# A change to a kernel

A Trainium2 kernel in raw Bass. Each change is traced through the code before it is run; then its result is given, and at the end why.

## The inputs

From the reference program:

~~~python
kernel_name = 'mk_gnn_preln_d4_gnn_r64_4d29ee'
~~~

The reference program's inputs, by name, type and shape:

~~~text
x: float32 [100000, 64]
src: int32 [50000]
dst: int32 [50000]
edge_type_8: int32 [50000]
edge_weight: float32 [50000]
L0_gnn_W_self0: float32 [64, 64]
L0_gnn_W_neigh0: float32 [64, 64]
L0_gnn_b0: float32 [64]
L0_gnn_W_self1: float32 [64, 64]
L0_gnn_W_neigh1: float32 [64, 64]
L0_gnn_b1: float32 [64]
L2_gnn_weight: float32 [8, 64, 64]
L2_gnn_self_loop_w: float32 [64, 64]
~~~

## The kernel

This version passes the check below. Parts that the changes do not touch are left out, as marked.

~~~python
import concourse.bass as bass
import numpy as np
from concourse import mybir
from contextlib import ExitStack
N, D, E, REL = 100000, 64, 50000, 8
C, K, U = 4, 3, 4
BLK, CAP, W = 128 * C, 128 * K, C * D
NB = -(-N // BLK)
NROWS = (NB + 1) * BLK
T = -(-E // 128)
CH = 14
T = -(-T // (2 * CH)) * 2 * CH
LEAD = 8
SMAX = NB + E // CAP
ITERS = -(-SMAX // U)
SROOM = ITERS * U + -(-LEAD // U) * U
J = -(-SROOM // 128)
PW = 5
TRASH = SROOM * CAP
TROWS = TRASH + 256
PC = 16
NP = NB * BLK // (128 * PC)
EPS = 1e-5
ROUND = float(3 << 22)
fp32, i32, bf16 = mybir.dt.float32, mybir.dt.int32, mybir.dt.bfloat16
ALU, ACT, AX = mybir.AluOpType, mybir.ActivationFunctionType, mybir.AxisListType
assert TROWS * PW % 128 == 0 and NB * BLK % (128 * PC) == 0 and 128 * T - E <= 256 and NB + 1 >= 128
def tensors(nc, ctx):
    def sb(name, shape, dt=fp32):
        return ctx.enter_context(nc.sbuf_tensor(name, shape, dt))
    def ps(name, shape):
        return ctx.enter_context(nc.psum_tensor(name, shape, fp32))
    sems = []
    def clear():
        nc.clear_and_free_semaphores(sems)
        nc.all_engine_barrier()
    ctx.callback(clear)
    def sem(name):
        sems.append(nc.alloc_semaphore(name))
        return sems[-1]
    return sb, ps, sem
def place_edges(nc, io, keepers):
    with ExitStack() as ctx:
        sb, ps, sem = tensors(nc, ctx)
        iota, ident, eps = keepers["iota"], keepers["ident"], keepers["eps"]
# ... lines 46 to 48 left out
        pidx = sb("pidx", [128, J])
# ... lines 50 to 52 left out
        tmp_i = sb("tmp_i", [128, 3, T], i32)
        blk = [sb(f"blk{a}", [128, T]) for a in range(2)]
        load = [sb(f"load{a}", [128, T, PW]) for a in range(2)]
        cur = [sb(f"cur{a}", [128, NB + 1]) for a in range(2)]
        pos = [sb(f"pos{a}", [128, T]) for a in range(2)]
        junk = [sb(f"junk{a}", [128, NB + 1]) for a in range(2)]
        nst, start = sb("nst", [128, NB]), sb("start", [128, NB])
        scan = [sb(f"scan{k}", [128, NB]) for k in range(2)]
        cols = sb("cols", [128, 3, J])
        diag = sb("diag", [128, 3 * J, 128])
        it_i = sb("it_i", [128, 1], i32)
        nothing = sb("nothing", [128, TROWS * PW // 128])
        ring_load = sb("ring_load", [128, 2, CH, PW])
        ring_pos = sb("ring_pos", [128, 2, CH], i32)
        px, pc_, psq, ph = (sb(n, [128, 2, PC, D]) for n in ("px", "pxc", "psq", "ph"))
        pst = sb("pst", [128, 2, 4, PC])
        tot = [ps(f"tot{a}", [128, 512]) for a in range(2)]
        rows = [ps(f"rows{k}", [128, 512]) for k in range(J)]
        iota_made, loaded, filled = sem("iota_made"), sem("edges_loaded"), sem("tables_filled")
        fill_made, order = sem("fill_made"), sem("vector_order")
        hist, hist_done = [sem(f"hist{a}") for a in range(2)], sem("hist_done")
        tot_done, diag_done, rows_done = sem("tot_done"), sem("diag_done"), sem("rows_done")
        ranked = [sem(f"ranked{a}") for a in range(2)]
        ring_made, ring_sent = [sem(f"ring_made{k}") for k in range(2)], [sem(f"ring_sent{k}") for k in range(2)]
        slot_taken = sem("slot_taken")
        x_in = [sem(f"x_in{k}") for k in range(2)]
        h_out = [sem(f"h_out{k}") for k in range(2)]
        centred, squared, varied, rooted, normed, pord = (sem(n) for n in ("centred", "squared", "varied", "rooted", "normed", "norm_order"))
        block = ctx.enter_context(nc.Block())
        x_v = io["x"][0:NP * PC * 128, :].rearrange("(b p c) d -> b p (c d)", p=128, c=PC)
        h_v = io["H0"][0:NP * PC * 128, :].rearrange("(b p c) d -> b p (c d)", p=128, c=PC)
        @block.sync
        def _(sp):
            for raw_t, name in zip((*raw, typ, wgt), ("dst", "src", "etype", "ew")):
                sp.dma_start(raw_t[:, :], io[name].rearrange("(p t) -> p t", t=T)).then_inc(loaded, 16)
            sp.wait_ge(fill_made, 2)
            for a in range(2):
                sp.dma_start(io["tab"][a].rearrange("(p r) w -> p (r w)", p=128), nothing[:, :]).then_inc(filled, 16)
            def load_x(b, u, n):
                sp.dma_start(px[:, u, :, :].rearrange("p c d -> p (c d)"), x_v[b, :, :]).then_inc(x_in[u], 16)
            for b in range(2):
                load_x(b, b, 0)
            for b in range(2, NP):
                sp.wait_ge(centred, b - 1)
                load_x(b, b % 2, 0)
        @block.gpsimd
        def _(pool):
            nc.gpsimd.iota(iota_i[:, :], pattern=[[1, NB + 1]], base=0, channel_multiplier=0).then_inc(iota_made, 1)
            nc.gpsimd.iota(pidx_i[:, :], pattern=[[128, J]], base=0, channel_multiplier=1).then_inc(iota_made, 1)
            nc.gpsimd.memset(nothing[:, :], 0.0).then_inc(fill_made, 1)
            pool.wait_ge(fill_made, 1)
            nc.gpsimd.memset(nothing[:, :].rearrange("p (r w) -> p r w", w=PW)[:, :, 1:2], 1.0).then_inc(fill_made, 1)
            pool.wait_ge(filled, 32)
            def scatter(a, i):
                for u in range(2):
                    n = (T // (2 * CH)) * a + i
                    pool.wait_ge(ranked[a], (2 * i + u + 1) * CH)
                    pool.sem_inc(slot_taken, 1)
                    until(pool, ring_sent[u], n * 16 * CH)
                    nc.gpsimd.tensor_copy(ring_load[:, u, :, :].bitcast(i32),
                                          load[a][:, bass.ds((2 * i + u) * CH, CH), :].bitcast(i32)).then_inc(ring_made[u], 1)
                    nc.gpsimd.tensor_copy(ring_pos[:, u, :], pos[a][:, bass.ds((2 * i + u) * CH, CH)]).then_inc(ring_made[u], 1)
                    pool.wait_ge(ring_made[u], n * 2 + 2)
                    pool.sem_inc(slot_taken, 1)
                    for c in range(CH):
                        nc.gpsimd.indirect_dma_start(
                            out=io["tab"][a], out_offset=bass.IndirectOffsetOnAxis(ap=ring_pos[:, u, c:c + 1], axis=0),
                            in_=ring_load[:, u, c, :], in_offset=None).then_inc(ring_sent[u], 16)
            scatter(0, 0)
            for a in range(2):
                with pool.Fori(1 - a, T // (2 * CH)) as i:
                    scatter(a, i)
            for u in range(2):
                pool.wait_ge(ring_sent[u], 2 * (T // (2 * CH)) * 16 * CH)
        @block.tensor
        def _(pe):
            for a in range(2):
                pe.wait_ge(hist_done, a + 1)
                nc.tensor.matmul(tot[a][:, 0:NB + 1], ones[:, 0:128], cur[a][:, :], start=True, stop=True)
                nc.tensor.matmul(tot[a][:, 256:256 + NB + 1], tri[:, :], cur[a][:, :], start=True, stop=True).then_inc(tot_done, 1)
                pe.wait_ge(diag_done, a + 1)
                for f in range(3):
                    for j in range(J):
                        mm = nc.tensor.matmul(rows[j][:, f * 128:(f + 1) * 128], ones[:, 0:128], diag[:, f * J + j, :], start=True, stop=True)
                mm.then_inc(rows_done, 1)
        @block.scalar
        def _(act):
            for b in range(NP):
                u = b % 2
                act.wait_ge(centred, b + 1)
                if b >= 2:
                    act.wait_ge(varied, b - 1)
                nc.scalar.activation(psq[:, u, :, :], pc_[:, u, :, :], ACT.Square).then_inc(squared, 1)
                act.wait_ge(varied, b + 1)
                nc.scalar.activation(pst[:, u, 2, :], pst[:, u, 1, :], ACT.Sqrt, bias=eps[:, :], scale=1.0 / D).then_inc(rooted, 1)
                act.wait_ge(normed, b + 1)
                act.dma_start(h_v[b, :, :], ph[:, u, :, :].rearrange("p c d -> p (c d)")).then_inc(h_out[u], 16)
            for u in range(2):
                act.wait_ge(h_out[u], 16 * len(range(u, NP, 2)))
        @block.vector
        def _(dve):
            count = [0]
            def link(ins):
                count[0] += 1
                ins.then_inc(order, 1)
                dve.wait_ge(order, count[0])
            v = nc.vector
            v.memset(ones[:, :], 1.0)
            v.memset(eps[:, :], EPS)
            for a in range(2):
                v.memset(cur[a][:, :], 0.0).then_inc(hist[a], 1)
            dve.wait_ge(iota_made, 2)
            v.tensor_copy(iota[:, :], iota_i[:, :])
            link(v.tensor_copy(pidx[:, :], pidx_i[:, :]))
            v.tensor_scalar(tri[:, :], iota[:, 0:128], pidx[:, 0:1], None, ALU.is_gt)
            v.tensor_scalar(ident[:, :], iota[:, 0:128], pidx[:, 0:1], None, ALU.is_equal)
            dve.wait_ge(loaded, 64)
            for a in range(2):
                v.tensor_scalar(tmp_i[:, 0, :], raw[a][:, :], BLK.bit_length() - 1, None, ALU.logical_shift_right)
                v.tensor_scalar(tmp_i[:, 1, :], raw[a][:, :], C.bit_length() - 1, 127, ALU.logical_shift_right, ALU.bitwise_and)
                link(v.tensor_scalar(tmp_i[:, 2, :], raw[a][:, :], C - 1, None, ALU.bitwise_and))
                v.tensor_copy(blk[a][:, :], tmp_i[:, 0, :])
                v.tensor_copy(load[a][:, :, 0].bitcast(i32), raw[1 - a][:, :])
                v.tensor_scalar(load[a][:, :, 1], tmp_i[:, 1, :], -1.0, None, ALU.mult)
                v.tensor_copy(load[a][:, :, 2], tmp_i[:, 2, :])
                v.tensor_copy(load[a][:, :, 3], typ[:, :])
                link(v.tensor_copy(load[a][:, :, 4], wgt[:, :]))
            def tally(a, col, seen):
                dve.wait_ge(hist[a], seen + 1)
                v.scalar_tensor_tensor(out=cur[a][:, :], in0=iota[:, :], scalar=blk[a][:, bass.ds(col, 1)], in1=cur[a][:, :],
                                       op0=ALU.is_equal, op1=ALU.add).then_inc(hist[a], 1)
            def rank(a, col):
                dve.wait_ge(hist[a], T + 1 + col)
                v.scalar_tensor_tensor(out=junk[a][:, :], in0=iota[:, :], scalar=blk[a][:, bass.ds(col, 1)], in1=cur[a][:, :],
                                       op0=ALU.is_equal, op1=ALU.mult, accum_out=pos[a][:, bass.ds(col, 1)]).then_inc(ranked[a], 1)
            def starts(a):
                dve.wait_ge(tot_done, a + 1)
                link(v.tensor_scalar(nst[:, :], tot[a][:, 0:NB], 1.0 / CAP, 0.5 - 0.5 / CAP, ALU.mult, ALU.add))
                link(v.tensor_scalar(nst[:, :], nst[:, :], ROUND, ROUND, ALU.add, ALU.subtract))
                link(v.tensor_scalar(nst[:, :], nst[:, :], 1.0, None, ALU.max))
                link(v.tensor_copy(scan[0][:, :], nst[:, :]))
                s, k = 1, 0
                while s < NB:
                    v.tensor_copy(scan[1 - k][:, 0:s], scan[k][:, 0:s])
                    link(v.tensor_tensor(scan[1 - k][:, s:NB], scan[k][:, s:NB], scan[k][:, 0:NB - s], ALU.add))
                    s, k = 2 * s, 1 - k
                end = scan[k]
                link(v.tensor_tensor(start[:, :], end[:, :], nst[:, :], ALU.subtract))
                link(v.tensor_scalar(cur[a][:, 0:NB], start[:, :], float(CAP), None, ALU.mult))
                v.tensor_tensor(cur[a][:, 0:NB], cur[a][:, 0:NB], tot[a][:, 256:256 + NB], ALU.add)
                v.tensor_scalar(cur[a][:, NB:NB + 1], tot[a][:, 256 + NB:257 + NB], float(TRASH), None, ALU.add)
                for j in range(J):
                    for f, (row, op) in enumerate(((start, ALU.is_le), (start, ALU.is_equal), (end, ALU.is_equal))):
                        if f == 2:
                            link(v.tensor_scalar(pst[:, 0, 0, j:j + 1], pidx[:, j:j + 1], 1.0, None, ALU.add))
                        link(v.scalar_tensor_tensor(out=junk[0][:, 0:NB], in0=row[:, :], scalar=(pst[:, 0, 0, j:j + 1] if f == 2 else pidx[:, j:j + 1]),
                                                    in1=ones[:, 0:NB], op0=op, op1=ALU.mult, accum_out=cols[:, f, j:j + 1]))
                link(v.tensor_scalar(cols[:, 1, :], cols[:, 1, :], -1.0, 1.0, ALU.mult, ALU.add))
                link(v.tensor_scalar(cols[:, 0, :], cols[:, 0, :], 1.0, None, ALU.subtract))
                link(v.scalar_tensor_tensor(out=cols[:, 2, :], in0=cols[:, 0, :], scalar=float(-NB), in1=cols[:, 2, :], op0=ALU.add, op1=ALU.mult))
                link(v.tensor_scalar(cols[:, 2, :], cols[:, 2, :], float(NB), None, ALU.add))
                if a == 1:
                    dve.wait_ge(rows_done, 1)
                for f in range(3):
                    for j in range(J):
                        dg = v.tensor_scalar(diag[:, f * J + j, :], ident[:, :], cols[:, f, j:j + 1], None, ALU.mult)
                        if (f, j) == (2, J - 1):
                            dg.then_inc(diag_done, 1)
                link(v.tensor_copy(it_i[:, :], end[:, NB - 1:NB]))
                link(v.tensor_scalar(it_i[:, :], it_i[:, :], U - 1, None, ALU.add))
                link(v.tensor_scalar(iters[a][:, :], it_i[:, :], U.bit_length() - 1, None, ALU.logical_shift_right))
                dve.wait_ge(rows_done, a + 1)
                for j in range(J):
                    v.tensor_copy(ids[a][:, 0, j * 128:(j + 1) * 128], rows[j][:, 0:128])
                    v.tensor_copy(keep[a][:, j * 128:(j + 1) * 128], rows[j][:, 128:256])
                    v.tensor_scalar(fresh[a][:, j * 128:(j + 1) * 128], rows[j][:, 128:256], -1.0, 1.0, ALU.mult, ALU.add)
                    link(v.tensor_copy(ids[a][:, 1, j * 128:(j + 1) * 128], rows[j][:, 256:384]))
            with dve.Fori(0, T // CH) as i:
                for c in range(CH):
                    tally(0, i * CH + c, i * CH + c)
            dve.wait_ge(hist[0], T + 1)
            link(v.memset(junk[0][:, :], 0.0))
            v.memset(junk[1][:, :], 0.0).then_inc(hist_done, 1)
            starts(0)
            with dve.Fori(0, T // CH) as i:
                for c in range(CH):
                    col = i * CH + c
                    rank(0, col)
                    tally(1, col, col)
                    tally(0, col, T + col)
            dve.wait_ge(hist[1], T + 1)
            link(v.memset(junk[0][:, :], 0.0))
            v.memset(junk[1][:, :], 0.0).then_inc(hist_done, 1)
            starts(1)
            with dve.Fori(0, T // CH) as i:
                for c in range(CH):
                    col = i * CH + c
                    rank(1, col)
                    tally(1, col, T + col)
            n = 0
            def nl(ins):
                nonlocal n
                n += 1
                ins.then_inc(pord, 1)
                dve.wait_ge(pord, n)
            def last(b):
                u = b % 2
                dve.wait_ge(rooted, b + 1)
                nl(v.reciprocal(pst[:, u, 3, :], pst[:, u, 2, :]))
                if b >= 2:
                    dve.wait_ge(h_out[u], 16 * (b // 2))
                v.scalar_tensor_tensor(out=ph[:, u, :, :], in0=pc_[:, u, :, :], scalar=0.0,
                                       in1=pst[:, u, 3, :].unsqueeze(2).to_broadcast([128, PC, D]), op0=ALU.max, op1=ALU.mult).then_inc(normed, 1)
            for b in range(NP):
                u = b % 2
                dve.wait_ge(x_in[u], 16 * (b // 2 + 1))
                nl(v.tensor_reduce(pst[:, u, 0, :], px[:, u, :, :], AX.X, ALU.add))
                nl(v.tensor_scalar(pst[:, u, 0, :], pst[:, u, 0, :], -1.0 / D, None, ALU.mult))
                if b >= 2:
                    dve.wait_ge(normed, b - 1)
                v.tensor_tensor(pc_[:, u, :, :], px[:, u, :, :], pst[:, u, 0, :].unsqueeze(2).to_broadcast([128, PC, D]), ALU.add).then_inc(centred, 1)
                if b >= 1:
                    last(b - 1)
                dve.wait_ge(squared, b + 1)
                v.tensor_reduce(pst[:, u, 1, :], psq[:, u, :, :], AX.X, ALU.add).then_inc(varied, 1)
            last(NP - 1)
def until(eng, sem, count):
    if not (isinstance(count, int) and count <= 0):
        eng.wait_ge(sem, count)
def phase(nc, io, keepers, tag, a, rows_of, h_of, x_of, weights, bias, x_to, h_to,
          degrees=False, weighted=False, relational=False, norm=True):
    with ExitStack() as ctx:
        sb, ps, sem = tensors(nc, ctx)
        iota, ident, eps = keepers["iota"], keepers["ident"], keepers["eps"]
        keep, fresh, ids, iters, dinv = (keepers[n][a] for n in ("keep", "fresh", "ids", "iters", "dinv"))
        sage = bias is not None
# ... lines 289 to 313 left out
        S = lambda name: [sem(q(f"{name}{u}")) for u in range(U)]
        edges_in, far_in, own_in, x_in, stored = S("edges_in"), S("far_in"), S("own_in"), S("x_in"), S("stored")
        placed, hot, spread_made, summed, added = S("placed"), S("hot"), S("spread_made"), S("summed"), S("added")
        meaned, product_made, mixed = S("meaned"), S("product_made"), S("mixed")
        totalled, centred, squared, varied, rooted, inverted, normed = (S(n) for n in ("totalled", "centred", "squared", "varied", "rooted", "inverted", "normed"))
# ... lines 319 to 329 left out
        def view(t):
            return t.rearrange("(b p c) d -> b p (c d)", p=128, c=C)
        def cd(ap):
            return ap.rearrange("p (c d) -> p c d", d=D)
        def wide(ap):
            return ap.unsqueeze(2).to_broadcast([128, C, D])
        def steps(eng, stages):
            for n in range(-lead, U):
                for stage, ahead in stages:
                    if n + ahead >= 0:
                        stage(n + ahead, (n + ahead) % U, (n + ahead) // U)
            with eng.Fori(1, eng.value_load(iters[0:1, 0:1], min_val=1, max_val=ITERS)) as i:
                for u in range(U):
                    for stage, ahead in stages:
                        stage(i * U + (u + ahead), (u + ahead) % U, i + (u + ahead) // U)
        def land(eng, sems, per_use, ahead):
            count = eng.value_load(iters[0:1, 0:1], min_val=1, max_val=ITERS)
            for u in range(U):
                eng.wait_ge(sems[u], (count + (ahead + U - 1 - u) // U) * 16 * per_use)
                eng.sem_inc(taken, 1)
        def before(u, r, back):
            return (u - back) % U, (r + 1 if u >= back else r)
        def store(eng):
            def stage(n, u, r):
                b = eng.value_load(ids[0:1, 1, bass.ds(n, 1)], min_val=0, max_val=NB)
                until(eng, normed[u] if norm else mixed[u], r + 1)
                for t, src in ((x_to, xn), (h_to, hn)):
                    if t is not None:
                        eng.dma_start(view(io[t])[bass.ds(b, 1), :, :].rearrange("b p w -> (b p) w"), src[:, u, :]).then_inc(stored[u], 16)
            return stage
        @block.sync
        def _(sp):
            def fetch_edges(n, u, r):
                until(sp, placed[u], r)
                until(sp, spread_made[u], r)
                sp.dma_start(edges[:, u, :, :].rearrange("p k w -> p (k w)"),
                             io["tab"][a][bass.ds(n * CAP, CAP), :].rearrange("(p k) w -> p (k w)", k=K)).then_inc(edges_in[u], 16)
            def fetch_block(t, dst, arrived, used):
                def stage(n, u, r):
                    b = sp.value_load(ids[0:1, 0, bass.ds(n, 1)], min_val=0, max_val=NB - 1)
                    until(sp, used[u], r)
                    sp.dma_start(dst[:, u, :], view(io[t])[bass.ds(b, 1), :, :].rearrange("b p w -> (b p) w")).then_inc(arrived[u], 16)
                return stage
            own_ahead, x_ahead = lead if relational else 5, norm_lead + 3
            steps(sp, [(fetch_edges, lead), *([(fetch_block(h_of, hb, own_in, turn_out), own_ahead)] if own else []),
                       *([(fetch_block(x_of, xb, x_in, mixed), x_ahead)] if x_of else []),
                       *([(store(sp), 0)] if relational else [])])
            if relational:
                land(sp, stored, n_out, 0)
            land(sp, edges_in, 1, lead)
            if own:
                land(sp, own_in, 1, own_ahead)
            if x_of:
                land(sp, x_in, 1, x_ahead)
        @block.gpsimd
        def _(pool):
            def gather(n, u, r):
                until(pool, edges_in[u], r * 16 + 16)
                pool.sem_inc(taken, 1)
                until(pool, kinds_made[u] if relational else spread_made[u], r)
                pool.sem_inc(taken, 1)
                for k in range(K):
                    nc.gpsimd.indirect_dma_start(
                        out=far[:, u, k, :], out_offset=None, in_=io[rows_of][0:NB * BLK, :],
                        in_offset=bass.IndirectOffsetOnAxis(ap=edges[:, u, k, 0:1].bitcast(i32), axis=0)).then_inc(far_in[u], 16)
            steps(pool, [(gather, lead)])
            land(pool, far_in, K, lead)
        @block.tensor
        def _(pe):
            def front(n, u, r):
                until(pe, placed[u], r + 1)
# ... lines 401 to 412 left out
                if degrees:
                    for k in range(K):
                        mm = nc.tensor.matmul(p[:, W:W + C], place[:, u, k, :], chunk[:, u, k, :], start=(k == 0), stop=(k == K - 1))
                mm.then_inc(summed[u], 1)
            def turn(n, u, r):
                until(pe, own_in[u], (r + 1) * 16)
                v, c = before(u, r, 1)
                until(pe, turn_out[v], c)
                if sage:
                    until(pe, meaned[u], r + 1)
                for s, t in ((0, mean), (1, hb)) if sage else ((1, hb),):
                    for j in range(2):
                        tr = nc.tensor.transpose(ps_turn[:, 2 * s + j, :], t[:, u, j * 128:(j + 1) * 128], ident[:, :])
                tr.then_inc(turn_made[u], 1)
# ... lines 427 to 436 left out
            def transpose(k):
                def stage(n, u, r):
                    if k == 0:
                        until(pe, kinds_made[u], r + 1)
                    if u * K + k >= 2 or not isinstance(n, int):
                        until(pe, kinds_out, n * K + k - 1)
                    for j in range(4):
                        t = nc.tensor.transpose(ps_kind[(u * K + k) % 2][:, j, :], by_kind[:, u % 2, k, j * 128:(j + 1) * 128], ident[:, :])
                    t.then_inc(kinds_turned, 1)
                return stage
# ... lines 447 to 465 left out
        @block.scalar
        def _(act):
            def distances(n, u, r):
                until(act, edges_in[u], r * 16 + 16)
                for k in range(K):
                    d = nc.scalar.activation(apart[:, u % 2, k, :], iota[:, 0:128], ACT.Abs, bias=edges[:, u, k, 1:2])
                d.then_inc(distance, 1)
            def placing(n, u, r):
                until(act, summed[u], r)
                until(act, distance, n + 1)
                nc.scalar.activation(place[:, u, :, :], apart[:, u % 2, :, :], ACT.Relu, bias=1.0, scale=-1.0).then_inc(placed[u], 1)
            def squares(n, u, r):
                until(act, centred[u], r + 1)
                until(act, varied[u], r)
                nc.scalar.activation(sq[:, u, :], xc[:, u, :], ACT.Square).then_inc(squared[u], 1)
            def root(n, u, r):
                until(act, varied[u], r + 1)
                nc.scalar.activation(st[:, u, 2, :], st[:, u, 1, :], ACT.Sqrt, bias=eps[:, :], scale=1.0 / D).then_inc(rooted[u], 1)
            def kinds(k):
                def stage(n, u, r):
                    until(act, kinds_turned, n * K + k + 1)
                    s = (u * K + k) % 2
                    nc.scalar.activation(kind_turned[:, s, :, :], ps_kind[s][:, :, :], ACT.Copy).then_inc(kinds_out, 1)
                return stage
            def evacuate(n, u, r):
                until(act, turn_made[u], r + 1)
                if sage:
                    nc.scalar.activation(turned[:, u % 2, :, :], ps_turn[:, :, :], ACT.Copy).then_inc(turn_out[u], 1)
                else:
                    v, c = before(u, r, 2)
                    until(act, summed[v], c)
                    nc.scalar.activation(turned[:, u % 2, 2:4, :], ps_turn[:, 2:4, :], ACT.Copy, scale=fresh[:, bass.ds(n, 1)]).then_inc(turn_out[u], 1)
            def activate(n, u, r):
                until(act, product_made[u], r + 1)
                until(act, stored[u], r * 16 * n_out)
                nc.scalar.activation(hn[:, u, :], ps_mix[u % 2][:, 0:W], ACT.Relu).then_inc(mixed[u], 1)
            place_edge = [(distances, 6), (placing, 6)]
            if relational:
                steps(act, [(kinds(0), 7), (squares, 2), (kinds(1), 7), (root, 1), (distances, 6), (kinds(2), 7), (evacuate, 6), (placing, 6)])
            elif norm:
                steps(act, [(root, 0), (distances, 6), (squares, 1), (placing, 6), *([(evacuate, 3)] if sage else []), (store(act), 0)])
            elif sage:
                steps(act, [(activate, 1), *place_edge, (evacuate, 3), (store(act), 0)])
            else:
                steps(act, [*place_edge, (store(act), 0)])
            if not relational:
                land(act, stored, n_out, 0)
        @block.vector
        def _(dve):
            v = nc.vector
            def chunks(n, u, r):
                until(dve, edges_in[u], r * 16 + 16)
                until(dve, summed[u], r)
                v.tensor_tensor(chunk[:, u, :, :], edges[:, u, :, 2:3].to_broadcast([128, K, C]),
                                iota[:, 0:C].unsqueeze(1).to_broadcast([128, K, C]), ALU.is_equal).then_inc(hot[u], 1)
            def weigh(n, u, r):
                until(dve, hot[u], 2 * r + 1)
                v.tensor_tensor(chunk[:, u, :, :], chunk[:, u, :, :], edges[:, u, :, 4:5].to_broadcast([128, K, C]), ALU.mult).then_inc(hot[u], 1)
            def spreading(k):
                def stage(n, u, r):
# ... lines 526 to 536 left out
            def kinds_hot(n, u, r):
                until(dve, edges_in[u], r * 16 + 16)
                v.tensor_tensor(kind[:, u, :, :], edges[:, u, :, 3:4].to_broadcast([128, K, REL]),
                                iota[:, 0:REL].unsqueeze(1).to_broadcast([128, K, REL]), ALU.is_equal).then_inc(kind_hot[u], 1)
            def kinds(k):
                def stage(n, u, r):
# ... lines 543 to 552 left out
            def count(n, u, r):
                until(dve, summed[u], r + 1)
                w, c = before(u, r, 1)
                until(dve, counted[w], c)
                v.scalar_tensor_tensor(out=deg[:, u, :], in0=deg[:, (u - 1) % U, :], scalar=keep[:, bass.ds(n, 1)],
                                       in1=ps_sum[u % 2][:, W:W + C], op0=ALU.mult, op1=ALU.add).then_inc(counted[u], 1)
            def add_up(n, u, r):
                until(dve, summed[u], r + 1)
                w, c = before(u, r, 1)
                until(dve, added[w], c)
                v.scalar_tensor_tensor(out=agg[:, u, :], in0=agg[:, (u - 1) % U, :], scalar=keep[:, bass.ds(n, 1)],
                                       in1=ps_sum[u % 2][:, 0:W], op0=ALU.mult, op1=ALU.add).then_inc(added[u], 1)
            def clamp(n, u, r):
                until(dve, counted[u], r + 1)
                v.tensor_scalar(st[:, u, 3, :], deg[:, u, :], 1.0, None, ALU.max).then_inc(clamped[u], 1)
            def invert(n, u, r):
                until(dve, clamped[u], r + 1)
                v.reciprocal(dinv[:, bass.ds(n, 1), :], st[:, u, 3, :].unsqueeze(1)).then_inc(inverse[u], 1)
            def average(n, u, r):
                if degrees:
                    until(dve, inverse[u], r + 1)
                until(dve, added[u], r + 1)
                v.tensor_tensor(cd(mean[:, u, :]), cd(agg[:, u, :]), wide(dinv[:, bass.ds(n, 1), :].rearrange("p a c -> p (a c)")), ALU.mult).then_inc(meaned[u], 1)
            def mix(n, u, r):
                until(dve, x_in[u], (r + 1) * 16)
# ... lines 578 to 582 left out
                if own:
                    v.scalar_tensor_tensor(out=xn[:, u, :], in0=ps_mix[u % 2][:, 0:W] if sage else agg[:, u, :], scalar=0.0, in1=xb[:, u, :],
                                           op0=ALU.max, op1=ALU.add).then_inc(mixed[u], 1)
                else:
                    v.tensor_tensor(xn[:, u, :], agg[:, u, :], xb[:, u, :], ALU.add).then_inc(mixed[u], 1)
            def total(n, u, r):
                until(dve, mixed[u], r + 1)
                v.tensor_reduce(st[:, u, 0, :], cd(xn[:, u, :]), AX.X, ALU.add, negate=True).then_inc(totalled[u], 1)
            def centre(n, u, r):
                until(dve, totalled[u], r + 1)
                v.scalar_tensor_tensor(out=cd(xc[:, u, :]), in0=wide(st[:, u, 0, :]), scalar=1.0 / D, in1=cd(xn[:, u, :]),
                                       op0=ALU.mult, op1=ALU.add).then_inc(centred[u], 1)
            def variance(n, u, r):
                until(dve, squared[u], r + 1)
                v.tensor_reduce(st[:, u, 1, :], cd(sq[:, u, :]), AX.X, ALU.add).then_inc(varied[u], 1)
            def reciprocal(n, u, r):
                until(dve, rooted[u], r + 1)
                v.reciprocal(st[:, u, 3, :], st[:, u, 2, :]).then_inc(inverted[u], 1)
            def last(n, u, r):
                until(dve, inverted[u], r + 1)
                v.scalar_tensor_tensor(out=cd(hn[:, u, :]), in0=cd(xc[:, u, :]), scalar=0.0, in1=wide(st[:, u, 3, :]),
                                       op0=ALU.max, op1=ALU.mult).then_inc(normed[u], 1)
            v.memset(agg[:, U - 1, :], 0.0).then_inc(primed, 1)
            v.memset(deg[:, U - 1, :], 0.0).then_inc(primed, 1)
# ... lines 607 to 616 left out
            else:
                steps(dve, [(chunks, 5), (mix, 1), *([(weigh, 5)] if weighted else []), (add_up, 3), s0, s1, s2])
def load_weights(nc, io, keepers):
    with ExitStack() as ctx:
        sb, _, sem = tensors(nc, ctx)
        cleared, loaded, parts, moved, order = (sem(n) for n in ("weights_cleared", "weights_loaded", "bias_parts", "parts_moved", "bias_order"))
        bias, part, rest = sb("bias_row", [1, 2, W]), sb("bias_part", [1, 2, 3, W], bf16), sb("bias_rest", [1, 2, W])
        pairs = (("w_sage0", "sage0"), ("w_sage1", "sage1"), ("w_self", "own"))
        block = ctx.enter_context(nc.Block())
        @block.gpsimd
        def _(pool):
            for _, dst in pairs:
                nc.gpsimd.memset(keepers[dst][:, :, :], 0.0).then_inc(cleared, 1)
        @block.sync
        def _(sp):
            sp.dma_start(bias[:, 0, :], io["b0"].unsqueeze(0)).then_inc(loaded, 16)
            sp.dma_start(bias[:, 1, :], io["b1"].unsqueeze(0)).then_inc(loaded, 16)
            sp.wait_ge(loaded, 32)
            sp.wait_ge(cleared, len(pairs))
            for name, dst in pairs:
                for half in range(2):
                    own = slice(D * half, D * half + D)
                    sp.dma_start(keepers[dst][own, :, own], io[name].rearrange("s i o -> i s o")).then_inc(loaded, 16)
            for j in range(REL // 2):
                for half in range(2):
                    sp.dma_start(keepers["w_rel"][D * half:D * half + D, j, :], io["w_rel"][2 * j + half, :, :]).then_inc(loaded, 16)
            sp.wait_ge(parts, 2)
            for b in range(2):
                for k in range(3):
                    sp.dma_start(keepers[f"b{b}"][k:k + 1, :], part[:, b, k, :]).then_inc(moved, 16)
            sp.wait_ge(loaded, 16 * (2 + 2 * len(pairs) + REL))
            sp.wait_ge(moved, 16 * 6)
        @block.vector
        def _(dve):
            v = nc.vector
            v.memset(keepers["zeros3"][:, :], 0.0)
            v.memset(keepers["ones3"][:, :], 1.0).then_inc(parts, 1)
            dve.wait_ge(loaded, 32)
            v.tensor_copy(part[:, :, 0, :], bias[:, :, :]).then_inc(order, 1)
            dve.wait_ge(order, 1)
            v.tensor_tensor(rest[:, :, :], bias[:, :, :], part[:, :, 0, :], ALU.subtract).then_inc(order, 1)
            dve.wait_ge(order, 2)
            v.tensor_copy(part[:, :, 1, :], rest[:, :, :]).then_inc(order, 1)
            dve.wait_ge(order, 3)
            v.tensor_tensor(rest[:, :, :], rest[:, :, :], part[:, :, 1, :], ALU.subtract).then_inc(order, 1)
            dve.wait_ge(order, 4)
            v.tensor_copy(part[:, :, 2, :], rest[:, :, :]).then_inc(parts, 1)
def build(nc, io):
    with ExitStack() as ctx:
        def sb(name, shape, dt=fp32):
            return ctx.enter_context(nc.sbuf_tensor(name, shape, dt))
        for name in ("H0", "H1", "X1", "H3", "X2", "H4", "X3", "H5"):
            io[name] = nc.dram_tensor(name, (NROWS, D), fp32).ap()
        io["tab"] = [nc.dram_tensor(f"placed_{a}", (TROWS, PW), fp32).ap() for a in ("dst", "src")]
        keepers = {
            "iota": sb("iota", [128, NB + 1]), "ident": sb("ident", [128, 128]), "eps": sb("eps", [128, 1]),
            "keep": [sb(f"keep{a}", [128, J * 128]) for a in range(2)],
            "fresh": [sb(f"fresh{a}", [128, J * 128]) for a in range(2)],
            "ids": [sb(f"ids{a}", [128, 2, J * 128], i32) for a in range(2)],
            "iters": [sb(f"iters{a}", [128, 1], i32) for a in range(2)],
            "dinv": [sb("dinv", [128, J * 128, C])] * 2,
            "sage0": sb("w_sage0", [128, 2, 2 * D]), "sage1": sb("w_sage1", [128, 2, 2 * D]), "own": sb("w_own", [128, 2, 2 * D]),
            "w_rel": sb("w_rel", [128, REL // 2, D]), "ones3": sb("ones3", [3, 128], bf16), "zeros3": sb("zeros3", [3, W], bf16),
            "b0": sb("b0", [3, W], bf16), "b1": sb("b1", [3, W], bf16),
        }
        load_weights(nc, io, keepers)
        place_edges(nc, io, keepers)
        phase(nc, io, keepers, "A", 0, "H0", "H0", None, "sage0", "b0", None, "H1", degrees=True, norm=False)
        phase(nc, io, keepers, "B", 0, "H1", "H1", "x", "sage1", "b1", "X1", "H3")
        phase(nc, io, keepers, "C", 1, "H3", None, "X1", None, None, "X2", "H4")
        phase(nc, io, keepers, "D", 0, "H4", "H4", "X2", "own", None, "X3", "H5", relational=True)
        phase(nc, io, keepers, "E", 0, "H5", None, "X3", None, None, "out", None, weighted=True, norm=False)
def kernel(**inputs):
# ... lines 690 to 692 left out
    def padded(a, n, fill):
        out = np.full((n, *a.shape[1:]), fill, a.dtype)
        out[:len(a)] = a
        return out
    g = {k: np.asarray(v) for k, v in inputs.items()}
    arrays = {
# ... lines 699 to 707 left out
        "b0": np.tile(g["L0_gnn_b0"], C), "b1": np.tile(g["L0_gnn_b1"], C),
    }
    nc = bacc.Bacc("TRN2", target_bir_lowering=False, num_devices=1)
    io = {n: nc.dram_tensor(f"in_{n}", a.shape, i32 if a.dtype == np.int32 else fp32, kind="ExternalInput").ap() for n, a in arrays.items()}
    io["out"] = nc.dram_tensor("out_x", (NROWS, D), fp32, kind="ExternalOutput").ap()
# ... lines 713 to 716 left out
~~~

## The check

Each version is built for the chip and then run in the instruction-level simulator with its race detector on. The run must end, and the outputs must be finite and agree with the reference within bounds. A version can fail by a data race, a semaphore race, a deadlock, NaN or inf, wrong values, a read of memory that it has not written, or a refusal by the build. The simulator fills memory that was never written with NaN and refuses most reads of bytes that still belong to an earlier tile.

## Change 1, to the kernel above

~~~diff
--- before.py
+++ after.py
@@ -7,9 +7,6 @@
 BLK, CAP, W = 128 * C, 128 * K, C * D
 NB = -(-N // BLK)
 NROWS = (NB + 1) * BLK
-T = -(-E // 128)
-CH = 14
-T = -(-T // (2 * CH)) * 2 * CH
 LEAD = 8
 SMAX = NB + E // CAP
 ITERS = -(-SMAX // U)
@@ -20,11 +17,14 @@
 TROWS = TRASH + 256
 PC = 16
 NP = NB * BLK // (128 * PC)
+T = -(-E // (128 * NP)) * NP
+CH = 14
+TALLIES = [T, 0]
 EPS = 1e-5
 ROUND = float(3 << 22)
 fp32, i32, bf16 = mybir.dt.float32, mybir.dt.int32, mybir.dt.bfloat16
 ALU, ACT, AX = mybir.AluOpType, mybir.ActivationFunctionType, mybir.AxisListType
-assert TROWS * PW % 128 == 0 and NB * BLK % (128 * PC) == 0 and 128 * T - E <= 256 and NB + 1 >= 128
+assert T % CH == 0 and TROWS * PW % 128 == 0 and NB * BLK % (128 * PC) == 0 and 128 * T - E <= 256 and NB + 1 >= 128
 def tensors(nc, ctx):
     def sb(name, shape, dt=fp32):
         return ctx.enter_context(nc.sbuf_tensor(name, shape, dt))
@@ -60,24 +60,27 @@
         scan = [sb(f"scan{k}", [128, NB]) for k in range(2)]
         cols = sb("cols", [128, 3, J])
         diag = sb("diag", [128, 3 * J, 128])
+        found, partial = sb("found", [128, CH, NB + 1]), sb("partial", [128, CH // 2, NB + 1])
         it_i = sb("it_i", [128, 1], i32)
         nothing = sb("nothing", [128, TROWS * PW // 128])
         ring_load = sb("ring_load", [128, 2, CH, PW])
         ring_pos = sb("ring_pos", [128, 2, CH], i32)
-        px, pc_, psq, ph = (sb(n, [128, 2, PC, D]) for n in ("px", "pxc", "psq", "ph"))
-        pst = sb("pst", [128, 2, 4, PC])
+        x0, x0_centred, x0_squares, h0 = (sb(n, [128, PC, D]) for n in ("x0", "x0_centred", "x0_squares", "h0"))
+        mean0, var0, root0, inverse0 = (sb(n, [128, PC]) for n in ("mean0", "var0", "root0", "inverse0"))
+        after = sb("after", [128, J])
         tot = [ps(f"tot{a}", [128, 512]) for a in range(2)]
         rows = [ps(f"rows{k}", [128, 512]) for k in range(J)]
         iota_made, loaded, filled = sem("iota_made"), sem("edges_loaded"), sem("tables_filled")
         fill_made, order = sem("fill_made"), sem("vector_order")
-        hist, hist_done = [sem(f"hist{a}") for a in range(2)], sem("hist_done")
+        hist, blocks_made = [sem(f"hist{a}") for a in range(2)], sem("blocks_made")
+        found_made, summed = sem("found_made"), sem("partial_sums")
         tot_done, diag_done, rows_done = sem("tot_done"), sem("diag_done"), sem("rows_done")
         ranked = [sem(f"ranked{a}") for a in range(2)]
         ring_made, ring_sent = [sem(f"ring_made{k}") for k in range(2)], [sem(f"ring_sent{k}") for k in range(2)]
         slot_taken = sem("slot_taken")
-        x_in = [sem(f"x_in{k}") for k in range(2)]
-        h_out = [sem(f"h_out{k}") for k in range(2)]
-        centred, squared, varied, rooted, normed, pord = (sem(n) for n in ("centred", "squared", "varied", "rooted", "normed", "norm_order"))
+        x_in, h_out = sem("x_in"), sem("h_out")
+        totalled, averaged, centred, squared, varied, rooted, inverted, normed = (
+            sem(n) for n in ("totalled", "averaged", "centred", "squared", "varied", "rooted", "inverted", "normed"))
         block = ctx.enter_context(nc.Block())
         x_v = io["x"][0:NP * PC * 128, :].rearrange("(b p c) d -> b p (c d)", p=128, c=PC)
         h_v = io["H0"][0:NP * PC * 128, :].rearrange("(b p c) d -> b p (c d)", p=128, c=PC)
@@ -88,13 +91,12 @@
             sp.wait_ge(fill_made, 2)
             for a in range(2):
                 sp.dma_start(io["tab"][a].rearrange("(p r) w -> p (r w)", p=128), nothing[:, :]).then_inc(filled, 16)
-            def load_x(b, u, n):
-                sp.dma_start(px[:, u, :, :].rearrange("p c d -> p (c d)"), x_v[b, :, :]).then_inc(x_in[u], 16)
-            for b in range(2):
-                load_x(b, b, 0)
-            for b in range(2, NP):
-                sp.wait_ge(centred, b - 1)
-                load_x(b, b % 2, 0)
+            def load_x(b):
+                until(sp, centred, b)
+                sp.dma_start(x0[:, :, :].rearrange("p c d -> p (c d)"), x_v[bass.ds(b, 1), :, :].rearrange("b p w -> (b p) w")).then_inc(x_in, 16)
+            load_x(0)
+            with sp.Fori(1, NP) as b:
+                load_x(b)
         @block.gpsimd
         def _(pool):
             nc.gpsimd.iota(iota_i[:, :], pattern=[[1, NB + 1]], base=0, channel_multiplier=0).then_inc(iota_made, 1)
@@ -102,32 +104,40 @@
             nc.gpsimd.memset(nothing[:, :], 0.0).then_inc(fill_made, 1)
             pool.wait_ge(fill_made, 1)
             nc.gpsimd.memset(nothing[:, :].rearrange("p (r w) -> p r w", w=PW)[:, :, 1:2], 1.0).then_inc(fill_made, 1)
+            nc.gpsimd.memset(partial[:, :, :], 0.0).then_inc(summed, 1)
+            pool.wait_ge(blocks_made, 1)
+            with pool.Fori(0, T // CH) as i:
+                nc.gpsimd.tensor_tensor(found[:, :, :], iota[:, :].unsqueeze(1).to_broadcast([128, CH, NB + 1]),
+                                        blk[1][:, bass.ds(i * CH, CH)].unsqueeze(2).to_broadcast([128, CH, NB + 1]), ALU.is_equal).then_inc(found_made, 1)
+                pool.wait_ge(found_made, i + 1)
+                pool.sem_inc(slot_taken, 1)
+                for half in range(2):
+                    pool.wait_ge(summed, 2 * i + half + 1)
+                    nc.gpsimd.tensor_tensor(partial[:, :, :], partial[:, :, :], found[:, half * (CH // 2):(half + 1) * (CH // 2), :], ALU.add).then_inc(summed, 1)
             pool.wait_ge(filled, 32)
-            def scatter(a, i):
-                for u in range(2):
-                    n = (T // (2 * CH)) * a + i
-                    pool.wait_ge(ranked[a], (2 * i + u + 1) * CH)
+            def scatter(i):
+                for a in range(2):
+                    pool.wait_ge(ranked[a], (i + 1) * CH)
                     pool.sem_inc(slot_taken, 1)
-                    until(pool, ring_sent[u], n * 16 * CH)
-                    nc.gpsimd.tensor_copy(ring_load[:, u, :, :].bitcast(i32),
-                                          load[a][:, bass.ds((2 * i + u) * CH, CH), :].bitcast(i32)).then_inc(ring_made[u], 1)
-                    nc.gpsimd.tensor_copy(ring_pos[:, u, :], pos[a][:, bass.ds((2 * i + u) * CH, CH)]).then_inc(ring_made[u], 1)
-                    pool.wait_ge(ring_made[u], n * 2 + 2)
+                    until(pool, ring_sent[a], i * 16 * CH)
+                    nc.gpsimd.tensor_copy(ring_load[:, a, :, :].bitcast(i32),
+                                          load[a][:, bass.ds(i * CH, CH), :].bitcast(i32)).then_inc(ring_made[a], 1)
+                    nc.gpsimd.tensor_copy(ring_pos[:, a, :], pos[a][:, bass.ds(i * CH, CH)]).then_inc(ring_made[a], 1)
+                    pool.wait_ge(ring_made[a], i * 2 + 2)
                     pool.sem_inc(slot_taken, 1)
                     for c in range(CH):
                         nc.gpsimd.indirect_dma_start(
-                            out=io["tab"][a], out_offset=bass.IndirectOffsetOnAxis(ap=ring_pos[:, u, c:c + 1], axis=0),
-                            in_=ring_load[:, u, c, :], in_offset=None).then_inc(ring_sent[u], 16)
-            scatter(0, 0)
+                            out=io["tab"][a], out_offset=bass.IndirectOffsetOnAxis(ap=ring_pos[:, a, c:c + 1], axis=0),
+                            in_=ring_load[:, a, c, :], in_offset=None).then_inc(ring_sent[a], 16)
+            scatter(0)
+            with pool.Fori(1, T // CH) as i:
+                scatter(i)
             for a in range(2):
-                with pool.Fori(1 - a, T // (2 * CH)) as i:
-                    scatter(a, i)
-            for u in range(2):
-                pool.wait_ge(ring_sent[u], 2 * (T // (2 * CH)) * 16 * CH)
+                pool.wait_ge(ring_sent[a], T * 16)
         @block.tensor
         def _(pe):
             for a in range(2):
-                pe.wait_ge(hist_done, a + 1)
+                pe.wait_ge(hist[a], 1 + TALLIES[a])
                 nc.tensor.matmul(tot[a][:, 0:NB + 1], ones[:, 0:128], cur[a][:, :], start=True, stop=True)
                 nc.tensor.matmul(tot[a][:, 256:256 + NB + 1], tri[:, :], cur[a][:, :], start=True, stop=True).then_inc(tot_done, 1)
                 pe.wait_ge(diag_done, a + 1)
@@ -137,18 +147,16 @@
                 mm.then_inc(rows_done, 1)
         @block.scalar
         def _(act):
-            for b in range(NP):
-                u = b % 2
+            def norm(b):
                 act.wait_ge(centred, b + 1)
-                if b >= 2:
-                    act.wait_ge(varied, b - 1)
-                nc.scalar.activation(psq[:, u, :, :], pc_[:, u, :, :], ACT.Square).then_inc(squared, 1)
+                nc.scalar.activation(x0_squares[:, :, :], x0_centred[:, :, :], ACT.Square).then_inc(squared, 1)
                 act.wait_ge(varied, b + 1)
-                nc.scalar.activation(pst[:, u, 2, :], pst[:, u, 1, :], ACT.Sqrt, bias=eps[:, :], scale=1.0 / D).then_inc(rooted, 1)
+                nc.scalar.activation(root0[:, :], var0[:, :], ACT.Sqrt, bias=eps[:, :], scale=1.0 / D).then_inc(rooted, 1)
                 act.wait_ge(normed, b + 1)
-                act.dma_start(h_v[b, :, :], ph[:, u, :, :].rearrange("p c d -> p (c d)")).then_inc(h_out[u], 16)
-            for u in range(2):
-                act.wait_ge(h_out[u], 16 * len(range(u, NP, 2)))
+                act.dma_start(h_v[bass.ds(b, 1), :, :].rearrange("b p w -> (b p) w"), h0[:, :, :].rearrange("p c d -> p (c d)")).then_inc(h_out, 16)
+            with act.Fori(0, NP) as b:
+                norm(b)
+            act.wait_ge(h_out, 16 * NP)
         @block.vector
         def _(dve):
             count = [0]
@@ -159,8 +167,7 @@
             v = nc.vector
             v.memset(ones[:, :], 1.0)
             v.memset(eps[:, :], EPS)
-            for a in range(2):
-                v.memset(cur[a][:, :], 0.0).then_inc(hist[a], 1)
+            v.memset(cur[0][:, :], 0.0).then_inc(hist[0], 1)
             dve.wait_ge(iota_made, 2)
             v.tensor_copy(iota[:, :], iota_i[:, :])
             link(v.tensor_copy(pidx[:, :], pidx_i[:, :]))
@@ -177,12 +184,14 @@
                 v.tensor_copy(load[a][:, :, 2], tmp_i[:, 2, :])
                 v.tensor_copy(load[a][:, :, 3], typ[:, :])
                 link(v.tensor_copy(load[a][:, :, 4], wgt[:, :]))
+            link(v.tensor_copy(after[:, :], pidx[:, :]))
+            v.tensor_scalar(after[:, :], pidx[:, :], 1.0, None, ALU.add).then_inc(blocks_made, 1)
             def tally(a, col, seen):
                 dve.wait_ge(hist[a], seen + 1)
                 v.scalar_tensor_tensor(out=cur[a][:, :], in0=iota[:, :], scalar=blk[a][:, bass.ds(col, 1)], in1=cur[a][:, :],
                                        op0=ALU.is_equal, op1=ALU.add).then_inc(hist[a], 1)
             def rank(a, col):
-                dve.wait_ge(hist[a], T + 1 + col)
+                dve.wait_ge(hist[a], TALLIES[a] + 1 + col)
                 v.scalar_tensor_tensor(out=junk[a][:, :], in0=iota[:, :], scalar=blk[a][:, bass.ds(col, 1)], in1=cur[a][:, :],
                                        op0=ALU.is_equal, op1=ALU.mult, accum_out=pos[a][:, bass.ds(col, 1)]).then_inc(ranked[a], 1)
             def starts(a):
@@ -203,9 +212,7 @@
                 v.tensor_scalar(cur[a][:, NB:NB + 1], tot[a][:, 256 + NB:257 + NB], float(TRASH), None, ALU.add)
                 for j in range(J):
                     for f, (row, op) in enumerate(((start, ALU.is_le), (start, ALU.is_equal), (end, ALU.is_equal))):
-                        if f == 2:
-                            link(v.tensor_scalar(pst[:, 0, 0, j:j + 1], pidx[:, j:j + 1], 1.0, None, ALU.add))
-                        link(v.scalar_tensor_tensor(out=junk[0][:, 0:NB], in0=row[:, :], scalar=(pst[:, 0, 0, j:j + 1] if f == 2 else pidx[:, j:j + 1]),
+                        link(v.scalar_tensor_tensor(out=junk[0][:, 0:NB], in0=row[:, :], scalar=(after if f == 2 else pidx)[:, j:j + 1],
                                                     in1=ones[:, 0:NB], op0=op, op1=ALU.mult, accum_out=cols[:, f, j:j + 1]))
                 link(v.tensor_scalar(cols[:, 1, :], cols[:, 1, :], -1.0, 1.0, ALU.mult, ALU.add))
                 link(v.tensor_scalar(cols[:, 0, :], cols[:, 0, :], 1.0, None, ALU.subtract))
@@ -230,52 +237,43 @@
             with dve.Fori(0, T // CH) as i:
                 for c in range(CH):
                     tally(0, i * CH + c, i * CH + c)
-            dve.wait_ge(hist[0], T + 1)
-            link(v.memset(junk[0][:, :], 0.0))
-            v.memset(junk[1][:, :], 0.0).then_inc(hist_done, 1)
             starts(0)
-            with dve.Fori(0, T // CH) as i:
-                for c in range(CH):
-                    col = i * CH + c
+            dve.wait_ge(summed, 1 + 2 * (T // CH))
+            v.tensor_reduce(cur[1][:, :], partial[:, :, :].rearrange("p c n -> p n c"), AX.X, ALU.add).then_inc(hist[1], 1)
+            starts(1)
+            def total(b):
+                dve.wait_ge(x_in, 16 * b + 16)
+                v.tensor_reduce(mean0[:, :], x0[:, :, :], AX.X, ALU.add, negate=True).then_inc(totalled, 1)
+            def average(b):
+                dve.wait_ge(totalled, b + 1)
+                v.tensor_scalar(mean0[:, :], mean0[:, :], 1.0 / D, None, ALU.mult).then_inc(averaged, 1)
+            def centre(b):
+                dve.wait_ge(averaged, b + 1)
+                v.tensor_tensor(x0_centred[:, :, :], x0[:, :, :], mean0[:, :].unsqueeze(2).to_broadcast([128, PC, D]), ALU.add).then_inc(centred, 1)
+            def variance(b):
+                dve.wait_ge(squared, b + 1)
+                v.tensor_reduce(var0[:, :], x0_squares[:, :, :], AX.X, ALU.add).then_inc(varied, 1)
+            def invert(b):
+                dve.wait_ge(rooted, b + 1)
+                v.reciprocal(inverse0[:, :], root0[:, :]).then_inc(inverted, 1)
+            def last(b):
+                dve.wait_ge(inverted, b + 1)
+                until(dve, h_out, 16 * b)
+                v.scalar_tensor_tensor(out=h0[:, :, :], in0=x0_centred[:, :, :], scalar=0.0,
+                                       in1=inverse0[:, :].unsqueeze(2).to_broadcast([128, PC, D]), op0=ALU.max, op1=ALU.mult).then_inc(normed, 1)
+            norm_at = {0: total, 1: average, 2: centre, 4: variance, 6: invert, 7: last}
+            def ranks(b):
+                for c in range(T // NP):
+                    col = b * (T // NP) + c
                     rank(0, col)
-                    tally(1, col, col)
-                    tally(0, col, T + col)
-            dve.wait_ge(hist[1], T + 1)
-            link(v.memset(junk[0][:, :], 0.0))
-            v.memset(junk[1][:, :], 0.0).then_inc(hist_done, 1)
-            starts(1)
-            with dve.Fori(0, T // CH) as i:
-                for c in range(CH):
-                    col = i * CH + c
                     rank(1, col)
-                    tally(1, col, T + col)
-            n = 0
-            def nl(ins):
-                nonlocal n
-                n += 1
-                ins.then_inc(pord, 1)
-                dve.wait_ge(pord, n)
-            def last(b):
-                u = b % 2
-                dve.wait_ge(rooted, b + 1)
-                nl(v.reciprocal(pst[:, u, 3, :], pst[:, u, 2, :]))
-                if b >= 2:
-                    dve.wait_ge(h_out[u], 16 * (b // 2))
-                v.scalar_tensor_tensor(out=ph[:, u, :, :], in0=pc_[:, u, :, :], scalar=0.0,
-                                       in1=pst[:, u, 3, :].unsqueeze(2).to_broadcast([128, PC, D]), op0=ALU.max, op1=ALU.mult).then_inc(normed, 1)
-            for b in range(NP):
-                u = b % 2
-                dve.wait_ge(x_in[u], 16 * (b // 2 + 1))
-                nl(v.tensor_reduce(pst[:, u, 0, :], px[:, u, :, :], AX.X, ALU.add))
-                nl(v.tensor_scalar(pst[:, u, 0, :], pst[:, u, 0, :], -1.0 / D, None, ALU.mult))
-                if b >= 2:
-                    dve.wait_ge(normed, b - 1)
-                v.tensor_tensor(pc_[:, u, :, :], px[:, u, :, :], pst[:, u, 0, :].unsqueeze(2).to_broadcast([128, PC, D]), ALU.add).then_inc(centred, 1)
-                if b >= 1:
-                    last(b - 1)
-                dve.wait_ge(squared, b + 1)
-                v.tensor_reduce(pst[:, u, 1, :], psq[:, u, :, :], AX.X, ALU.add).then_inc(varied, 1)
-            last(NP - 1)
+                    tally(0, col, TALLIES[0] + col)
+                    tally(1, col, TALLIES[1] + col)
+                    if c in norm_at:
+                        norm_at[c](b)
+            ranks(0)
+            with dve.Fori(1, NP) as b:
+                ranks(b)
 def until(eng, sem, count):
     if not (isinstance(count, int) and count <= 0):
         eng.wait_ge(sem, count)
~~~

### Trace

1. Hunks in order.
- `T` becomes `-(-E // (128 * NP)) * NP`, `TALLIES = [T, 0]` appears, and the assert gains `T % CH == 0`.
- SBUF: `found`, `partial`, `after` and single-buffered `x0`, `x0_centred`, `x0_squares`, `h0`, `mean0`, `var0`, `root0`, `inverse0` replace `px`, `pxc`, `psq`, `ph`, `pst`.
- Semaphores: `hist_done` and `norm_order` go; `blocks_made`, `found_made`, `partial_sums` and the single norm ones come.
- Sync and scalar queues: norm loops become `Fori`.
- GpSimd: counts the second table's blocks; `scatter(i)` alternates tables, one ring slot each.
- PE: waits on `hist[a]`.
- Vector: no memset of `cur[1]`, a reduce into `cur[1]`, both `starts` before any rank, ranks mixed with the norm.

2. Constants. NB = 196, J = 3, and NP = 196·512/2048 = 49. T = ceil(50000/6272)·49 = 8·49 = 392, the former value. T/CH = 28 and T/NP = 8. 128·392 − 50000 = 176, within 256. `norm_at` keys 0, 1, 2, 4, 6, 7 all lie in range(8), so every norm stage is emitted. NP and E are defined before T.

3. Space. Added per partition: found 14·197·4 = 11032, partial 7·197·4 = 5516, after 12. The four norm tiles fall from 32768 to 16384, the statistics from 512 to 256. Net is 16560 − 16640 = −80 bytes, so there is no growth beyond padding. PSUM stays at 2 + 3 banks. Semaphores: 11 removed, 13 added, fewer than one phase's lists of four.

4. Does GpSimd read unwritten bytes? It reads `iota` and `blk[1]` behind `pool.wait_ge(blocks_made, 1)`. That increment sits on the second write of `after`, which follows the linked copies that close `blk` and `iota`. `partial` is zeroed by its own memset, `summed` = 1. The operands are all fp32 SBUF tiles with zero-step broadcasts on later dims, and partitions stay on dim 0. No PSUM is touched, which the Trainium skill's GPSIMD page forbids.

5. Counting loop by hand.
- i = 0: found written, `found_made` 1 waited; half 0 waits `summed` ≥ 1 and makes 2; half 1 waits 2 and makes 3.
- i = 14: waits 29 and 30.
- i = 27: waits 55 and 56, ends at 57.
The vector wait is 1 + 2·28 = 57. Slices 0:7 and 7:14 cover all 14 columns, and 28·14 = 392 columns.

6. Can `found` of trip i+1 overwrite the half still being added? No wait lies between them. Both touch the same partitions, and the GPSIMD page states that a core starts instruction N+1 when it finishes its share of N; the hazard it names is reading partitions another core wrote. Each core rewrites only what it has itself finished reading. The read-after-write pairs do have waits (`found_made`, `summed`). This rests on that statement alone.

7. `cur[1]` has lost its memset. Its first writer is now `v.tensor_reduce(cur[1]...)` over `p n c`, seven values per block, giving the full per-partition histogram, and `hist[1]` becomes 1. PE waits `1 + TALLIES[1]` = 1, so it reads after that write. For a = 0 it waits 393: memset plus 392 tallies. The vector queue then waits on `tot_done` before rewriting `cur[a]`, and PE's wait on `hist[a]` replaces the removed `hist_done` and T+1 waits. The junk memsets only carried an increment; `junk` is only ever written.

8. Does running both `starts` back to back disturb shared tiles? `starts(0)` ends after `rows_done` ≥ 1, with linked evacuations of `rows`. PE rewrites `rows` only at `diag_done` ≥ 2, issued later. `diag` is rewritten after `rows_done` 1, while `nst`, `scan` and `cols` stay in one engine's linked chain. `after` is written once before many links and holds pidx + 1, as the old scratch did.

9. Rank and tally numbers.
- col 0: `rank(0)` needs `hist[0]` 393, present; `rank(1)` needs `hist[1]` 1, present; tallies give 394 and 2.
- col 200: needs 593 and 201, exactly what 200 earlier tallies leave.
- col 391: needs 784 and 392, present.
Each rank reads before the same column's tally, so positions match the old ordering. The tally's write behind the rank's read stands without a wait between them in the starting kernel too, which passes, and the next reader waits on `hist`.

10. Scatter. Trip i waits `ranked[a]` ≥ 14(i+1), then `ring_sent[a]` ≥ 224i, which is all earlier DMAs from that slot. So `ring_load` and `ring_pos` are free when rewritten. `ring_made` ≥ 2i+2 covers both copies. At i = 27 the wait is 6048 and the end wait 6272 = T·16. Only the full sum is ever awaited, so the DMA page's warning about partial counts from a second DMA does not bite. Table fills are covered by `filled` 32.

11. Norm single buffering, block b.
- `x0`: the load of b waits `centred` ≥ b; both readers, total and centre, precede that. The vector wait is 16b+16, and only one load is in flight.
- `x0_centred`: centre(b+1) comes after variance(b) waited `squared` b+1 and after last(b).
- `x0_squares`: scalar rewrites it only after having waited `varied` b+1.
- `var0`: invert(b) waited `rooted` b+1 before variance(b+1).
- `root0`: scalar waited `normed` b+1, and last waits `inverted`.
- `h0`: last(b) waits `h_out` ≥ 16b, all previous stores; b = 0 is skipped by `until`.
- Scalar's end wait is 784 = 16·49.
The mean uses `negate=True` then 1/D, so the add subtracts it.

12. Could the coupled queues lock? Variance at c = 4 needs Square, which needs `centred` from c = 2. Invert at c = 6 needs the root, which needs `varied` from c = 4. Last at c = 7 needs the store of b−1, released by `normed` b. The load of b+1 needs only `centred` b+1. GpSimd waits only on `blocks_made` and `filled` before counting, neither dependent on `summed`. No cycle appears.

13. Semaphore races: PE's `hist[1]` ≥ 1 can be met only by the reduce, since tallies follow `starts(1)`. `summed`, `found_made` and the norm counters have one incrementing engine each.

14. Weighing. No fault was found. The riskiest new access is GpSimd's rewrite of `found` behind an unfinished add; next is `cur[1]` without its memset, closed by the reduce's `.then_inc(hist[1], 1)`. A builder objection to `ALU.is_equal` in a GpSimd `tensor_tensor` remains a small uncertainty, on which the Trainium skill does not say. The forecast is a pass.

Verdict before the run: it passes the check (chance of passing: 82 in 100).

### Result

The version was refused by the build.

~~~text
AssertionError: tensor_tensor on nc.gpsimd: is_equal with in0 dt.float32, in1 dt.float32 and out dt.float32 has no Pool-engine datapath: with a floating-point out the Pool engine runs only pow, or add, subtract and mult on floating-point inputs (neuron-cc: NCC_IBIR766 "the Pool engine only supports pow/add/subtract/mult for float TensorTensor", or NCC_IXCG966 / NCC_IXCG083 when in0 is a 32- or 64-bit integer); use nc.vector.tensor_tensor
  line 711, in kernel: build(nc, io)
  line 681, in build: place_edges(nc, io, keepers)
  line 100, in place_edges: @block.gpsimd
  line 110, in _: nc.gpsimd.tensor_tensor(found[:, :, :], iota[:, :].unsqueeze(1).to_broadcast([128, CH, NB + 1]),
~~~

## Trying a fix

The build refuses one instruction: `nc.gpsimd.tensor_tensor(found[:, :, :], ...)` with `ALU.is_equal`, where `iota`, `blk[1]` and `found` are all fp32. The message says that with a floating-point output the Pool engine runs only pow, or add, subtract and mult. The change set this off by moving the second table's counting from `tally` on the vector queue to a GpSimd loop. Step 14 named this risk but left it open. The following `ALU.add` into `partial` is a permitted form, and no other printed Pool tensor_tensor compares. A repair that makes the comparison on another engine must guard `found` in both directions across queues. The vector queue suits, since it made `iota` and `blk[1]` and is in its first counting loop; GpSimd keeps the summing.

~~~diff
--- before.py
+++ after.py
@@ -108,6 +108,4 @@
             pool.wait_ge(blocks_made, 1)
             with pool.Fori(0, T // CH) as i:
-                nc.gpsimd.tensor_tensor(found[:, :, :], iota[:, :].unsqueeze(1).to_broadcast([128, CH, NB + 1]),
-                                        blk[1][:, bass.ds(i * CH, CH)].unsqueeze(2).to_broadcast([128, CH, NB + 1]), ALU.is_equal).then_inc(found_made, 1)
                 pool.wait_ge(found_made, i + 1)
                 pool.sem_inc(slot_taken, 1)
@@ -238,4 +236,7 @@
                 for c in range(CH):
                     tally(0, i * CH + c, i * CH + c)
+                dve.wait_ge(summed, 2 * i + 1)
+                v.tensor_tensor(found[:, :, :], iota[:, :].unsqueeze(1).to_broadcast([128, CH, NB + 1]),
+                                blk[1][:, bass.ds(i * CH, CH)].unsqueeze(2).to_broadcast([128, CH, NB + 1]), ALU.is_equal).then_inc(found_made, 1)
             starts(0)
             dve.wait_ge(summed, 1 + 2 * (T // CH))
~~~

The comparison now runs on the vector engine, where `chunks` already compares fp32 broadcasts. Trip i writes `found` after `summed` reaches 2i + 1, so both earlier adds are done; GpSimd adds after `found_made` reaches i + 1. Each next increment follows the other queue's wait, so the two cannot race or lock, and the end count stays 57. No space is added. What remains is a second fault that the refused build hid, in the reworked norm or rank loops. Chance of passing: 83 in 100.

The patched version passed the check.

The pass confirms that the refusal is gone and that the patched version meets the check in the simulator; it was not run on a chip. The run showed no second fault in the norm or rank loops. The message refuses the comparison with a floating-point output and names the vector engine as the remedy; it does not show that every repair must use another engine. The patch cures the fault: the vector engine makes the one-hot, and GpSimd still sums it. It gives up GpSimd's comparison, and vector work between tallies now waits for earlier adds. `pool.wait_ge(blocks_made, 1)` is left as redundant order, since `found_made` comes later on the same vector queue.

## Why change 1 failed

The rule that decides the case comes from the build's message and concerns the operation together with its dtypes: operands in permitted memory and of a permitted shape are not enough for a Pool `tensor_tensor`. Before the change the second table was counted by `tally` on the vector queue, so its comparison did not reach GpSimd, whose printed compute instructions were iota, memsets and copies.

On a chip. The build refuses this version, so no program exists and nothing reaches a chip.

The trace in hindsight. Step 4 left a gap. It checked dtype, memory, broadcast and PSUM for the new operands, but did not ask whether GpSimd has the operation `ALU.is_equal` on fp32. Step 14 then named exactly that operation and set it aside as "a small uncertainty". The printed code gave a hint: in the starting kernel every printed `ALU.is_equal` stands under the vector engine, while GpSimd's printed work is iota, memset, copies and indirect DMAs.

Step 12 misplaces a wait: `pool.wait_ge(filled, 32)` stands after the counting loop, and before the loop GpSimd waits on `fill_made` and `blocks_made`. Step 8 says that `after` is written once; it is written twice, and the second write leaves pidx + 1. Neither slip affected the result. Step 6's argument about rewriting `found` without a wait was put to no run: the first build was refused, and in the patched version the vector engine writes `found` after a wait on `summed`. The counts of step 5 carry over, with 57 still the final value of `summed`.

To carry over. When a change puts a `tensor_tensor` on GpSimd, check the ALU operation together with the input and output dtypes, not only memory space and shape: with a floating-point output the build accepts only pow, or add, subtract and mult on floating-point inputs, so a comparison is refused.
